# A change to a kernel

A Trainium2 kernel in raw Bass. Each change is traced through the code before it is run; then its result is given, and at the end why.

## The kernel

This version passes the check below. Parts that the changes do not touch are left out, as marked.

~~~python
from contextlib import ExitStack
import math
import concourse.bass as bass
from concourse import mybir
F32 = mybir.dt.float32
F32R = mybir.dt.float32r
I32 = mybir.dt.int32
U32 = mybir.dt.uint32
ALU = mybir.AluOpType
ACT = mybir.ActivationFunctionType
AX_X = mybir.AxisListType.X
P = 128
BANK = 512
MAGIC = 12582912.0
LN2_HI, LN2_LO = 0.693145751953125, 1.42860682030941723e-6
TWO_PI = (6.28125, 0.0019350051879882812, 3.0199157663446e-07)
BIG = 3.0e38
def resid_stack_kernel(nc, x, lengths, languages, labels, codebook, log_dt, C_ri, log_A_real, A_imag, D_skip,
                       W1, Wr, A_lang, B_lang, W2, A_lab, B_lab, W3, scale_log, A3_lora, B3_lora, out):
    B, H, L = x.shape
    N = A_imag.shape[1]
    NC = L // P
    E, R, _ = A_lang.shape
    ER = E * R
    NL, _, RL = A_lab.shape
    LR = NL * RL
    R3 = A3_lora.shape[0]
    K_CODES = codebook.shape[0]
    HB = 2
    TILES = H // HB
    SPAN = 32
    LOWC = ER + E + LR
    C_H, C_LOG, C_LOW = L, L + ER, L + ER + E
    MW = L + LOWC
    EW = L + ER
    KP = 2 * P
    PARTS = P // SPAN
    MULT = SPAN + 2 * PARTS + 2
    assert (B, N, ER, LR, HB * B, L // SPAN) == (64, 64, 128, 160, P, SPAN)
    MT = EW // P
    kpad = nc.dram_tensor("kpad", [H, 2, KP], F32, kind="Internal").ap()
    cursor = [(nc.sbuf_base + 31) // 32 * 32]
    def place(name, shape, dt, at=None):
        off = cursor[0] if at is None else at
        size = 4 * math.prod(shape[1:])
        t = nc.alloc_sbuf_tensor_at(name, shape, dt, offset=off)
        cursor[0] = off + (size + 31) // 32 * 32
        return t
    QUARTERS = 4
    QO = L // QUARTERS
    QT_TILES = QO // P
    QCOLS = QT_TILES * L
    ident = place("ident", [P, P], F32)
    iota = place("iota", [P, K_CODES], F32)
# ... lines 55 to 65 left out
    region_carry = cursor[0]
# ... lines 67 to 73 left out
    cursor[0] = after_lowrank
    Bw3 = place("Bw3", [P, NC, 3 * RL], F32)
    A3 = [place("A3a", [P, NC, QO], F32)]
    region_q = cursor[0]
# ... lines 78 to 82 left out
    cb = place("cb", [P, K_CODES], F32)
# ... lines 84 to 89 left out
    scale3 = place("scale3", [P, NC, NC], F32)
    inv_scale3 = place("inv_scale3", [P, NC, NC], F32)
    assert cursor[0] <= nc.sbuf_usable_end, cursor[0]
    E1 = place("E1", [P, NC, EW], F32, at=region_m)
    A2 = place("A2", [P, NC, L], F32)
    LA = place("LA", [P, NC, NL, RL], F32)
    W2s = place("W2s", [P, 2, L], F32)
    B3s = place("B3s", [2 * R3, L], F32R)
    A3hh = place("A3hh", [2 * R3, L], F32R)
    A3lo = place("A3lo", [2 * R3, L], F32R)
    assert cursor[0] <= region_carry, (cursor[0], region_carry)
# ... lines 101 to 107 stand in the diff
    C_U, C_W, C_CHUNK = slice(SPAN, SPAN + PARTS), slice(SPAN + PARTS, SPAN + 2 * PARTS), SPAN + 2 * PARTS
    theta = place("theta", [P, H, MULT], F32, at=region_q)
    turns = place("turns", [P, H, MULT], F32)
    rem = place("rem", [P, H, MULT], F32)
# ... lines 112 to 116 left out
    assert cursor[0] <= region_q + 4 * (5 * QCOLS + 2 * 1024)
    Kh = place("Kh", [H, P], F32R)
    Kl = place("Kl", [H, P], F32R)
    assert cursor[0] <= region_q + 4 * (5 * QCOLS + 2 * 1024)
# ... lines 121 to 133 stand in the diff
    len_i = place("len_i", [P, B], I32)
    len_f = place("len_f", [P, B], F32)
    ids_i = place("ids_i", [P, 2], I32)
    ids_f = place("ids_f", [P, 2], F32)
# ... lines 138 to 141 left out
    codesT = place("codesT", [K_CODES, 3, P], F32)
    sel = place("sel", [K_CODES, K_CODES], F32)
    assert cursor[0] <= region_carry + 4 * NC * EW
    CB = NC * B
    SB = CB - B
# ... lines 147 to 150 left out
    QB = place("QB", [P, HB, PARTS, SPAN], F32, at=at_quant3)
# ... lines 152 to 167 left out
    SL_ROWS = NC // HB
# ... lines 169 to 176 left out
    low3 = place("low3", [P, 3, RL], F32)
    lowTs = place("lowTs", [3 * RL, P], F32R)
    assert cursor[0] <= region_lowrank + 4 * NC * QO, (cursor[0], region_lowrank)
    with ExitStack() as ctx:
        bank = [ctx.enter_context(nc.psum_tensor(f"bank{n}", [P, BANK], F32)) for n in range(8)]
# ... lines 182 to 195 stand in the diff
        kf_ready, kh_ready, kl_ready = sem("kf_ready"), sem("kh_ready"), sem("kl_ready")
        b3_hi, b3_lo = sem("b3_hi"), sem("b3_lo")
        quant_init, quant_done, v_used = sem("quant_init"), sem("quant_done"), sem("v_used")
        qt_full, qt_free, a3_ready = sem("qt_full"), sem("qt_free"), sem("a3_ready")
        m_full, m_taken, m_lo, lowrank_hi, lowrank_lo = sem("m_full"), sem("m_taken"), sem("m_lo"), sem("lowrank_hi"), sem("lowrank_lo")
        passed = {e: sem(f"waits_passed_{e}") for e in ("dve", "pool")}
        def hold(eng, name):
# ... lines 203 to 221 stand in the diff
        M_LAST = mno["m", LAST_Q, 0]
        def m_bank(n):
            return bank[2 + n % 6 if n < M_LAST else 4 + n % 4]
        def m_before(n):
            return max([k + 1 for k in range(n) if m_bank(k) is m_bank(n)], default=0)
        def stage(j):
            return bank[jobno[j] % 2]
        def m_parts(q, mt):
            cols = slice(q * QO, (q + 1) * QO)
# ... lines 231 to 244 left out
        def load_toep(i):
            for k in range(PARTS):
                src = bass.AP(kpad.tensor, HB * i * 2 * KP + P - SPAN * k - SPAN + 1, [[1, SPAN], [KP, 2 * HB], [1, P]])
# ... lines 248 to 265 left out
        with nc.Block() as block:
            @block.sync
            def _(sp):
# ... lines 269 to 272 left out
                def load_q(i):
                    sp.wait_ge(xq_done, HB * i)
                    load_x(i, X, x_loaded)
                def load_T(i):
                    sp.wait_ge(xT_done, HB * i)
                    load_x(i, XT, xt_loaded)
# ... lines 279 to 311 stand in the diff
                sp.wait_ge(consts_ready, 1)
                sp.dma_start(kpad[:, :, 0:P], zpad[:, :, :]).then_inc(kpad_stored, 16)
                sp.dma_start(Drow[:, :], D_skip.rearrange("(a h) -> a h", a=1)).then_inc(ld_d, 16)
                for it in range(NC):
                    sp.dma_start(LA[:, it, :, :], A_lab[:, it * P:(it + 1) * P, :].rearrange("l i r -> i l r")).then_inc(ld_la, 16)
# ... lines 317 to 354 left out
            def _(pool):
# ... lines 356 to 386 left out
                def step(ins):
                    n_step[0] += 1
                    ins.then_inc(pool_step, 1)
                    pool.wait_ge(pool_step, n_step[0])
# ... lines 391 to 398 left out
                pool.affine_select(out=ident[:, :], in_=ident[:, :], compare_op=ALU.not_equal, fill=1.0, base=0,
                                   pattern=[[-1, P]], channel_multiplier=1).then_inc(consts_ready, 1)
                pool.wait_ge(consts_ready, 1)
                def finish_quarter(q):
                    for t in range(QT_TILES):
                        pool.wait_ge(v_used, QT_TILES * q + t + 1)
# ... lines 405 to 430 stand in the diff
                    if j == ("lap", MT - 1):
                        pool.wait_ge(lowrank_hi, 3)
                        pool.tensor_tensor(Ml[:, :, C_H:C_LOW], AT[:, :, :], Mh[:, :, C_H:C_LOW].bitcast(F32), ALU.subtract).then_inc(lowrank_lo, 1)
                        pool.tensor_tensor(Ml[:, :, C_LOW:MW], LAp[:, 0:NC, :], Mh[:, :, C_LOW:MW].bitcast(F32), ALU.subtract).then_inc(lowrank_lo, 1)
                        pool.tensor_tensor(BLl[:, :], LAp[:, NC, :], BLh[:, :].bitcast(F32), ALU.subtract).then_inc(lowrank_lo, 1)
# ... lines 436 to 441 left out
                    elif name == "m":
                        q, mt = which
                        n = mno[j]
                        pool.wait_ge(m_taken, n + 1)
                        rows, hi, lo = m_parts(q, mt)
                        if mt == MT:
                            rows = slice(2 * RL, 3 * RL)
                            lo = hi = hi[2 * RL:3 * RL, :]
                            pool.wait_ge(m_lo, n)
                            pool.wait_ge(a3_ready, QT_TILES * min(q + 2, QUARTERS))
# ... lines 452 to 458 stand in the diff
                            expand_b(0, first=True)
                            pool.wait_ge(qb_step, Q_STEPS)
                        elif j == ("m", LAST_Q, 4):
                            pool.wait_ge(tab_out, 1)
                            expand_c(None, Q_STEPS)
# ... lines 464 to 481 left out
            def _(pe):
                def state_transpose(i, first=False):
# ... lines 484 to 486 left out
                    for hh in range(HB):
                        last = pe.transpose(psZ[0][:, hh * P:(hh + 1) * P], QB[:, hh, :, :].rearrange("p k r -> p (k r)"), ident[:, :])
                    last.then_inc(bT_done, 1)
                def chunk_states(i, hh, first=False):
# ... lines 491 to 495 left out
                    for n, (w, p) in enumerate(PARTS3):
                        last = pe.matmul(psZ[hh][:, 0:SB].rearrange("p (c b) -> p c b", b=B), (Bh, Bl)[w][:, hh, :],
# ... lines 498 to 535 left out
                def low_gated(i):
                    pe.wait_ge(hgTl_done, i + 1)
                    for n, (a, b) in enumerate(((hgTh, BLh), (hgTh, BLl), (hgTl, BLh))):
                        last = pe.matmul(psL[:, ER + E:LOWC], a[:, :], b[:, :], start=False, stop=(n == 2), skip_group_check=True)
# ... lines 540 to 547 left out
                def low_out(i):
                    pe.wait_ge(lowTl_done, i + 1)
                    for nh in range(2):
                        last = pe.matmul(psO[nh][:, :], lowTs[:, :], R2s[:, nh * BANK:(nh + 1) * BANK], start=False, stop=True)
# ... lines 552 to 575 left out
                pe.wait_ge(consts_ready, 1)
                def several(j, count, one):
                    if jobno[j] >= 2:
                        pe.wait_ge(stage_free, jobno[j] - 1)
                    for n in range(count):
                        last = one(stage(j), n)
# ... lines 582 to 590 stand in the diff
                        pe.wait_ge(b3_lo, 2)
                        pe.wait_ge(a3_pad, 1)
                    o = (q * QT_TILES + t) * P
                    cols = slice(half * BANK, (half + 1) * BANK)
                    factors = ((B3s[:, o:o + P], A3hh[:, cols]), (B3s[:, o:o + P], A3lo[:, cols]))
                    several(("delta", q, n), 2, lambda ps, m: pe.matmul(ps[:, :], *factors[m], start=(m == 0), stop=(m == 1)))
                def w2t(ot, half):
# ... lines 598 to 601 left out
                def codes_t():
                    pe.wait_ge(places_ready, 1)
                    src = (cbw[:, 3, :], tau[:, 0:K_CODES], cb[:, :])
                    several(("codesT",), 3, lambda ps, n: pe.transpose(ps[0:K_CODES, n * P:(n + 1) * P], src[n], ident[:, :]))
                def codes():
# ... lines 607 to 609 left out
                def nat4_t():
                    pe.wait_ge(nat4_ready, 1)
                    several(("nat4",), 4, lambda ps, n: pe.transpose(ps[:, n * H:(n + 1) * H], nat4[:, n, :], ident[0:H, 0:H]))
                def at(g):
                    if g == 0:
                        pe.wait_ge(ld_rank, 48)
                    several(("at", g), 4, lambda ps, n: pe.transpose(
# ... lines 617 to 632 stand in the diff
                                             start=(it == 0), stop=(it == NC - 1))
                    last.then_inc(qt_full, 1)
                def lap(mt):
                    if mt == 0:
                        pe.wait_ge(ld_la, 16 * NC)
# ... lines 638 to 640 left out
                def a3(q, n):
# ... lines 642 to 645 left out
                def kern():
# ... lines 647 to 649 left out
                    for h in range(H):
                        last = pe.matmul(bank[2][0:SPAN, PARTS * h:PARTS * (h + 1)], Vt[:, h, :], X1T[:, h, 0:PARTS], start=True, stop=True)
                    last.then_inc(kern_full, 1)
                def kern_transpose():
                    pe.wait_ge(kf_ready, 1)
                    for k in range(PARTS):
                        last = pe.transpose(bank[3][0:H, k * SPAN:(k + 1) * SPAN], Kt[:, k, :], ident[0:SPAN, 0:SPAN])
                    last.then_inc(kernT_full, 1)
                def m(q, mt):
                    n = mno[("m", q, mt)]
                    if mt == 0:
                        pe.wait_ge(stage_free, jobno[("a3", q, 3)] + 1)
                        pe.wait_ge(a3_ready, QT_TILES * (q + 1))
                        if q == 0:
                            pe.wait_ge(qt_free, NC)
                            pe.wait_ge(bw_ready, 3)
                    if m_before(n):
                        pe.wait_ge(m_taken, m_before(n))
                    rows = 3 * RL if mt == MT else P
                    for kt in range(NC):
# ... lines 670 to 676 stand in the diff
                    do[name](*which)
                    if j == ("m", LAST_Q, 4):
                        state_transpose(0, first=True)
                    elif j == ("m", LAST_Q, 5):
# ... lines 681 to 703 left out
            def _(act):
                def x_hi(i, hh, first=False):
# ... lines 706 to 708 left out
                    cols = slice(hh * B, (hh + 1) * B)
# ... lines 710 to 785 left out
                def step(ins):
                    n_step[0] += 1
                    ins.then_inc(act_step, 1)
                    act.wait_ge(act_step, n_step[0])
                def take(j, out, in_, scale=1.0):
                    act.wait_ge(stage_full, jobno[j] + 1)
                    act.activation(out, in_, ACT.Copy, scale=scale).then_inc(stage_free, 1)
                def sines(k):
                    act.wait_ge(tab_rem, k + 1)
                    rows = slice(k * HH, (k + 1) * HH)
# ... lines 796 to 802 left out
                def state_columns():
# ... lines 804 to 808 left out
                    for hh, rows in enumerate((lo_n, hi_n)):
                        for n, (t, scale) in enumerate(((pow_r, 1.0), (pow_i, 1.0), (pow_i, -1.0))):
                            last = act.activation(coef[rows, :, :, n], t[rows, hh:H:HB, C_CHUNK:MULT], ACT.Copy, scale=scale)
                    last.then_inc(cols_ready, 1)
                def kernel_rows():
# ... lines 814 to 819 stand in the diff
                    step(act.activation(nat[:, 4, :], nat[:, 3, :], ACT.Sin, scale=0.5))
                    step(act.activation(nat[:, 5, :], nat[:, 3, :], ACT.Abs))
                    act.activation(nat[:, 6, :], nat[:, 5, :], ACT.Sin, bias=half_pi[0:H, 0:1], scale=-0.5).then_inc(nat_sin, 1)
                def init_quarter(q):
                    act.activation(qq[q][:, :, :].rearrange("p t k -> p (t k)"), cb[:, 0:1].to_broadcast([P, QCOLS]), ACT.Copy).then_inc(quant_init, 1)
# ... lines 825 to 849 stand in the diff
                        take(j, tabs[:, :, :], stage(j)[:, 0:4 * H].rearrange("p (q h) -> p q h", q=4))
                    elif name == "at":
                        g = which[0]
                        take(j, AT[:, 4 * g:4 * g + 4, 0:ER], stage(j)[:, :].rearrange("p (c e) -> p c e", c=4))
                    elif name == "wrt":
                        take(j, AT[:, :, ER:ER + E], stage(j)[:, 0:NC * E].rearrange("p (c e) -> p c e", c=NC))
                    elif name == "qt":
                        kt = which[0]
                        if kt == 2:
                            act.wait_ge(bw_ready, 3)
                            act.wait_ge(kpad_stored, 16)
                            act.wait_ge(early_done, 1)
                        s = 2 + 3 * (kt % 2)
                        act.wait_ge(qt_full, kt + 1)
# ... lines 864 to 871 stand in the diff
                        if mt == MT - 1:
                            act.wait_ge(stage_free, jobno[j] + 1)
                            act.activation(Mh[:, :, C_H:C_LOW], AT[:, :, :], ACT.Copy).then_inc(lowrank_hi, 1)
                            act.activation(Mh[:, :, C_LOW:MW], LAp[:, 0:NC, :], ACT.Copy).then_inc(lowrank_hi, 1)
                            act.activation(BLh[:, :], LAp[:, NC, :], ACT.Copy).then_inc(lowrank_hi, 1)
# ... lines 877 to 881 left out
                    else:
                        q, mt = which
                        n = mno[j]
                        rows, hi, _ = m_parts(q, mt)
                        act.wait_ge(m_full, n + 1)
                        act.activation(hi, m_bank(n)[rows, 0:QO], ACT.Copy)
                        if n == 0:
                            act.wait_ge(lowrank_lo, 3)
# ... lines 890 to 898 stand in the diff
                        elif j == ("m", LAST_Q, 3):
                            for hh in range(HB):
                                x_hi(0, hh, first=True)
# ... lines 902 to 932 left out
            def _(dve):
# ... lines 934 to 958 left out
                LEVELS = ((0, ODD, BEFORE_ODD), (1, slice(3, 4), slice(1, 2)), (1, slice(5, 6), slice(3, 4)), (0, EVEN, BEFORE_EVEN))
# ... lines 960 to 992 left out
                    def step(ins):
                        done[0] += 1
                        ins.then_inc(gate_step, 1)
                        dve.wait_ge(gate_step, GATE_STEPS * i + done[0])
# ... lines 997 to 1074 left out
                def step(ins):
                    n_step[0] += 1
                    ins.then_inc(dve_step, 1)
                    dve.wait_ge(dve_step, n_step[0])
                def exp_to(dst, src, rows, w):
                    t = [ex[0:rows, n, 0:w] for n in range(6)]
                    bits = ex_bits[0:rows, 0:w]
                    step(dve.tensor_scalar(t[0], src, -87.0, 88.0, ALU.max, ALU.min))
                    step(dve.tensor_scalar(t[1], t[0], 1.0 / math.log(2.0), MAGIC, ALU.mult, ALU.add))
                    step(dve.tensor_scalar(t[2], t[1], MAGIC, None, ALU.subtract))
                    step(dve.scalar_tensor_tensor(t[3], t[2], -LN2_HI, t[0], ALU.mult, ALU.add))
                    step(dve.scalar_tensor_tensor(t[4], t[2], -LN2_LO, t[3], ALU.mult, ALU.add))
                    step(dve.tensor_scalar(t[5], t[4], 1.0 / math.factorial(7), None, ALU.mult))
                    for n in range(6, 0, -1):
                        step(dve.scalar_tensor_tensor(t[5], t[5], 1.0 / math.factorial(n), t[4], ALU.add, ALU.mult))
                    step(dve.tensor_scalar(t[5], t[5], 1.0, None, ALU.add))
                    step(dve.tensor_scalar(bits, t[2], 127.0, float(1 << 23), ALU.add, ALU.mult))
                    step(dve.tensor_tensor(dst, t[5], bits.bitcast(F32), ALU.mult))
                def reduce_angle(dst, ang, tmp):
                    step(dve.tensor_scalar(tmp, ang, 1.0 / (2 * math.pi), MAGIC, ALU.mult, ALU.add))
                    step(dve.tensor_scalar(tmp, tmp, MAGIC, None, ALU.subtract))
                    step(dve.scalar_tensor_tensor(dst, tmp, -TWO_PI[0], ang, ALU.mult, ALU.add))
                    step(dve.scalar_tensor_tensor(dst, tmp, -TWO_PI[1], dst, ALU.mult, ALU.add))
                    return dve.scalar_tensor_tensor(dst, tmp, -TWO_PI[2], dst, ALU.mult, ALU.add)
# ... lines 1099 to 1126 left out
                dve.tensor_scalar(places, places, 1.0, None, ALU.subtract).then_inc(places_ready, 1)
                for n, (lo_part, raw, hi_part) in enumerate(((B3s[R3:2 * R3, :], B3raw[R3:2 * R3, :], B3s[R3:2 * R3, :]),
                                                             (A3lo[0:R3, :], A3raw[0:R3, :], A3hh[0:R3, :]))):
                    dve.wait_ge(b3_hi, n + 1)
                    dve.tensor_tensor(lo_part, raw, hi_part.bitcast(F32), ALU.subtract).then_inc(b3_lo, 1)
# ... lines 1132 to 1191 stand in the diff
                step(dve.tensor_copy(held[:, 0:1], cb[:, 0:1]))
                step(dve.tensor_copy(held[:, 1:K_CODES], kept_code[:, 0:K_CODES - 1]))
                step(dve.tensor_tensor(kept_code, kept_code, held, ALU.subtract))
                rise = kept_code
                n_kept = dve.value_load(n_steps[0:1, 0:1], min_val=0, max_val=K_CODES - 1)
                CH = step_t.shape[2]
# ... lines 1198 to 1200 left out
                def rise_from(k, at, vf, qf, first):
# ... lines 1202 to 1208 left out
                    for c in range(n_ch):
                        cols = slice(c * CH, (c + 1) * CH)
                        dve.wait_ge(dve_step, at + c + 1)
                        dve.tensor_tensor(qf[:, cols], qf[:, cols], step_t[:, c, :], ALU.add).then_inc(dve_step, 1)
                per = 2 * n_ch
                groups = QT_TILES * NC
                for q in range(QUARTERS):
                    tiles = slice(q * QT_TILES, (q + 1) * QT_TILES)
                    vf, df, qf = (t[:, :, :].rearrange("p t k -> p (t k)") for t in (vq, dq[q % 2], qq[q]))
# ... lines 1218 to 1223 stand in the diff
                        step(dve.tensor_tensor(vq[:, t, :], vq[:, t, :], dq[q % 2][:, t, :], ALU.add))
                    step(dve.tensor_tensor(vg, vg, inv_g, ALU.mult))
                    dve.wait_ge(quant_init, q + 1)
                    base = n_step[0]
# ... lines 1228 to 1255 left out
                def angles(half):
                    rows = slice(half * HH, (half + 1) * HH)
# ... lines 1258 to 1343 left out
    shape = inputs["x"].shape
# ... lines 1345 to 1348 left out
~~~

## The check

Each version is built for the chip and then run in the instruction-level simulator with its race detector on. The run must end, and the outputs must be finite and agree with the reference within bounds. A version can fail by a data race, a semaphore race, a deadlock, NaN or inf, wrong values, a read of memory that it has not written, or a refusal by the build. The simulator fills memory that was never written with NaN and refuses most reads of bytes that still belong to an earlier tile. The race detector takes semaphore waits and drains, with what follows from them, as order. Queue order serves between TensorE's matmuls and transposes, except in the row-tile case below; on another engine it does not order a compute instruction's write after an earlier compute instruction's read, whatever the distance. It also counts as data races, when nothing orders them, two engines on one PSUM bank and 32-partition quadrant, reads included; two matmuls from different row tiles of one tiling mode into one bank and quadrant; and two Pool instructions in which different Q7 cores both read or both write the same 16 partitions, the cores being counted from each operand's start partition. A wait on an engine's compute instruction covers its earlier compute instructions. Most reads of SBUF or PSUM bytes last written under another tensor's name are refused, padding included.

## Change 1, to the kernel above

~~~diff
--- before.py
+++ after.py
@@ -101,7 +101,9 @@
     A3.append(place("A3b", [P, NC, QO], F32, at=region_lowrank))
     m32 = place("m32", [P, 2, QO], F32)
     assert cursor[0] <= after_lowrank
-    B3n = place("B3n", [P, NC, 2, R3], F32, at=region_q + 4 * (5 * QCOLS + 2 * 1024))
+    B3n = place("B3n", [P, NC, R3], F32, at=region_q + 4 * (5 * QCOLS + 2 * 1024))
+    nat = place("nat", [H, 16, N], F32)
+    assert cursor[0] <= region_q + 4 * (6 * QCOLS + 2 * 1024)
     B3raw = place("B3raw", [2 * R3, L], F32, at=region_q + 4 * (6 * QCOLS + 2 * 1024))
     A3raw = place("A3raw", [2 * R3, L], F32)
     HH = H // 2
@@ -121,13 +123,15 @@
     at_turns, at_expo = region_q + 4 * H * MULT, region_q + 12 * H * MULT
     toep = place("toep", [P, HB, 2, P], F32R, at=at_turns)
     Vt = place("Vt", [P, H, SPAN], F32, at=region_q - 4 * NC * QO)
-    nat = place("nat", [H, 16, N], F32, at=region_carry + 4 * 2 * EW)
-    logs = place("logs", [H, 1 + N], F32)
+    logs = place("logs", [H, 1 + N], F32, at=region_q + 4 * (6 * QCOLS + 2 * 1024))
     exps = place("exps", [H, 1 + N], F32)
     c_in = place("c_in", [H, N, 2], F32)
     nat4 = place("nat4", [H, 4, 2 * N], F32)
-    ex = place("ex", [P, 6, H + 1], F32)
-    ex_bits = place("ex_bits", [P, H + 1], I32)
+    nx = place("nx", [H, 7, 1 + N], F32)
+    nx_bits = place("nx_bits", [H, 1 + N], I32)
+    assert cursor[0] <= region_q + 4 * (7 * QCOLS + 2 * 1024)
+    ex = place("ex", [P, 6, NC * NC], F32, at=region_carry + 4 * 2 * EW)
+    ex_bits = place("ex_bits", [P, NC * NC], I32)
     A_nat = place("A_nat", [P, L], F32)
     Wr_nat = place("Wr_nat", [E, L], F32)
     BwIn = place("BwIn", [P, NC, RL], F32)
@@ -182,14 +186,15 @@
         def sem(name):
             return ctx.enter_context(nc.semaphore(name))
         ld_kgen, ld_codes, ld_ids, ld_d = sem("ld_kgen"), sem("ld_codes"), sem("ld_ids"), sem("ld_d")
-        ld_b3, ld_rank, ld_w1, ld_blang, ld_la = sem("ld_b3"), sem("ld_rank"), sem("ld_w1"), sem("ld_blang"), sem("ld_la")
+        ld_b3, ld_a3, ld_rank, ld_blang, ld_la = sem("ld_b3"), sem("ld_a3"), sem("ld_rank"), sem("ld_blang"), sem("ld_la")
+        ld_w1 = [sem(f"ld_w1_block{it}") for it in range(NC)]
         ld_w2, ld_w3 = [sem("ld_w2a"), sem("ld_w2b")], [sem(f"ld_w3_tile{t}") for t in range(QT_TILES)]
         kpad_stored = sem("kpad_stored")
         consts_ready, pool_step, bw_ready, e1_ready, a2_ready = (
             sem("consts_ready"), sem("pool_step"), sem("bw_ready"), sem("e1_ready"), sem("a2_ready"))
         dve_step, act_step, stage_full, stage_free = sem("dve_step"), sem("act_step"), sem("stage_full"), sem("stage_free")
         places_ready, sel_ready, early_done = sem("places_ready"), sem("sel_ready"), sem("early_done")
-        nat_rem, nat_sin, nat4_ready = sem("nat_rem"), sem("nat_sin"), sem("nat4_ready")
+        nat_rem, nat_sin, nat_den, nat_inv, nat4_ready = sem("nat_rem"), sem("nat_sin"), sem("nat_den"), sem("nat_inv"), sem("nat4_ready")
         tab_rem, tab_sin, tab_pow, tab_out = sem("tab_rem"), sem("tab_sin"), sem("tab_pow"), sem("tab_out")
         exp_ready, exp_done, cols_ready, a3_pad = sem("exp_ready"), sem("exp_done"), sem("cols_ready"), sem("a3_pad")
         kern_full, kern_taken, kernT_full = sem("kern_full"), sem("kern_taken"), sem("kernT_full")
@@ -203,19 +208,19 @@
             eng.sem_inc(passed[name], 1)
         def deltas(q):
             return [("delta", q, n) for n in range(2 * QT_TILES)]
-        order = [("b3t", 0), ("b3t", 1), ("codesT",)] + deltas(0) + [("w2t", 0, 0), ("w2t", 0, 1)]
-        between = {0: [("codes",)], 1: [("nat4",), ("at", 0), ("at", 1), ("wrt",)], 2: deltas(1), 5: deltas(2), NC - 1: deltas(3)}
+        order = [("b3t", 0), ("b3t", 1), ("w2t", 0, 0), ("w2t", 0, 1), ("qt0", 0), ("codesT",)] + deltas(0) + [("qt0", 1), ("codes",)]
+        between = {1: [("at", 0), ("at", 1), ("wrt",)], 2: deltas(1), 4: [("nat4",)], 5: deltas(2)}
         for kt in range(NC):
             if kt + 1 < NC:
                 order += [("w2t", kt + 1, 0), ("w2t", kt + 1, 1)]
             order += [("qt", kt)] + between.get(kt, [])
-        order += [("a3", 0, n) for n in range(4)] + [("lap", mt) for mt in range(MT)]
+        order += [("a3", 0, n) for n in range(4)] + [("lap", mt) for mt in range(MT)] + deltas(3)
         for q in range(QUARTERS):
             for mt in range(MT + 1):
                 order += [("m", q, mt)]
-                if q + 1 < QUARTERS and mt in (2, 4, 6, 8):
-                    order += [("a3", q + 1, mt // 2 - 1)]
-        jobs = [j for j in order if j[0] not in ("qt", "m")]
+                if q + 1 < QUARTERS and mt in (3, 5, 7, 8):
+                    order += [("a3", q + 1, (3, 5, 7, 8).index(mt))]
+        jobs = [j for j in order if j[0] not in ("qt0", "qt", "m")]
         jobno = {j: n for n, j in enumerate(jobs)}
         mno = {j: n for n, j in enumerate(j for j in order if j[0] == "m")}
         LAST_Q = QUARTERS - 1
@@ -279,33 +284,33 @@
                 def load_within(i):
                     sp.wait_ge(t0_done, HB * i)
                     load_toep(i)
-                for n in range(2):
-                    sp.dma_start(B3n[:, :, n, :], B3_lora.rearrange("(t p) r -> p t r", p=P)).then_inc(ld_b3, 16)
-                    sp.dma_start(A3raw[n * R3:(n + 1) * R3, :], A3_lora).then_inc(ld_b3, 16)
-                sp.dma_start(cb[:, :], bass.AP(codebook.tensor, 0, [[0, P], [1, K_CODES]])).then_inc(ld_codes, 16)
-                sp.dma_start(scale3[:, :, :], scale_log.rearrange("(t p) g a -> p t (g a)", p=P)).then_inc(ld_codes, 16)
-                sp.dma_start(logs[:, 0:1], log_dt.rearrange("(h a) -> h a", a=1)).then_inc(ld_kgen, 16)
-                sp.dma_start(logs[:, 1:1 + N], log_A_real).then_inc(ld_kgen, 16)
-                sp.dma_start(nat[:, 0, :], A_imag).then_inc(ld_kgen, 16)
-                sp.dma_start(c_in[:, :, :], C_ri).then_inc(ld_kgen, 16)
-                for ot in range(NC):
-                    sp.dma_start(E1[:, ot, 0:L], W1[ot * P:(ot + 1) * P, :]).then_inc(ld_w1, 16)
                 def load_w2(ot):
                     sp.dma_start(W2s[:, ot % 2, :], W2[ot * P:(ot + 1) * P, :]).then_inc(ld_w2[ot % 2], 16)
                 def load_w3(q, t):
                     sp.dma_start(vq[:, t, :], W3[q * QO + t * P:q * QO + (t + 1) * P, :]).then_inc(ld_w3[t], 16)
+                sp.dma_start(B3n[:, :, :], B3_lora.rearrange("(p t) r -> p t r", t=NC)).then_inc(ld_b3, 16)
+                sp.dma_start(cb[:, :], bass.AP(codebook.tensor, 0, [[0, P], [1, K_CODES]])).then_inc(ld_codes, 16)
                 load_w2(0)
-                load_w2(1)
-                for it in range(NC):
-                    sp.dma_start(E1[:, it, L:EW].rearrange("p (e r) -> p e r", e=E),
-                                 B_lang[:, it * P:(it + 1) * P, :].rearrange("e o r -> o e r")).then_inc(ld_blang, 16)
+                for n in range(2):
+                    sp.dma_start(A3raw[n * R3:(n + 1) * R3, :], A3_lora).then_inc(ld_a3, 16)
+                sp.dma_start(scale3[:, :, :], scale_log.rearrange("(t p) g a -> p t (g a)", p=P)).then_inc(ld_codes, 16)
                 for t in range(QT_TILES):
                     load_w3(0, t)
+                load_w2(1)
                 sp.dma_start(len_i[:, :], bass.AP(lengths.tensor, 0, [[0, P], [1, B]])).then_inc(ld_ids, 16)
                 for hh in range(HB):
                     rows = slice(hh * B, (hh + 1) * B)
                     sp.dma_start(ids_i[rows, 0:1], languages.rearrange("(b a) -> b a", a=1)).then_inc(ld_ids, 16)
                     sp.dma_start(ids_i[rows, 1:2], labels.rearrange("(b a) -> b a", a=1)).then_inc(ld_ids, 16)
+                for it in range(NC):
+                    sp.dma_start(E1[:, it, L:EW].rearrange("p (e r) -> p e r", e=E),
+                                 B_lang[:, it * P:(it + 1) * P, :].rearrange("e o r -> o e r")).then_inc(ld_blang, 16)
+                sp.wait_ge(b3_lo, 2)
+                sp.wait_ge(a3_pad, 1)
+                sp.dma_start(logs[:, 0:1], log_dt.rearrange("(h a) -> h a", a=1)).then_inc(ld_kgen, 16)
+                sp.dma_start(logs[:, 1:1 + N], log_A_real).then_inc(ld_kgen, 16)
+                sp.dma_start(nat[:, 0, :], A_imag).then_inc(ld_kgen, 16)
+                sp.dma_start(c_in[:, :, :], C_ri).then_inc(ld_kgen, 16)
                 sp.dma_start(A_nat[:, :], A_lang.rearrange("e r d -> (e r) d")).then_inc(ld_rank, 16)
                 sp.dma_start(Wr_nat[:, :], Wr).then_inc(ld_rank, 16)
                 sp.dma_start(BwIn[:, :, :], B_lab.rearrange("(t p) r -> p t r", p=P)).then_inc(ld_rank, 16)
@@ -405,26 +410,125 @@
                         rounded = qq[q][:, t, :].rearrange("p (g k) -> p g k", g=NC)
                         step(pool.tensor_tensor(rounded, rounded, scale3[:, q * QT_TILES + t, :].unsqueeze(2).broadcast_to([P, NC, P]), ALU.mult))
                     pool.tensor_tensor(qq[q][:, :, :], qq[q][:, :, :], dq[q % 2][:, :, :], ALU.add).then_inc(quant_done, 1)
-                pool.wait_ge(ld_b3, 64)
-                pool.tensor_tensor(A3lo[R3:, :], A3raw[R3:, :], A3raw[R3:, :], ALU.subtract).then_inc(a3_pad, 1)
-                pool.wait_ge(a3_pad, 1)
-                pool.wait_ge(ld_w1, 16 * NC)
-                for it in range(NC):
+                def madd(out, a, scale, b):
+                    step(pool.tensor_scalar(nx[:, 6, 0:out.shape[1]], a, scale, None, ALU.mult))
+                    step(pool.tensor_tensor(out, nx[:, 6, 0:out.shape[1]], b, ALU.add))
+                def exp_to(dst, src, w):
+                    t = [nx[:, n, 0:w] for n in range(6)]
+                    bits = nx_bits[:, 0:w]
+                    step(pool.tensor_scalar(t[0], src, -87.0, 88.0, ALU.max, ALU.min))
+                    step(pool.tensor_scalar(t[1], t[0], 1.0 / math.log(2.0), MAGIC, ALU.mult, ALU.add))
+                    step(pool.tensor_scalar(t[2], t[1], MAGIC, None, ALU.subtract))
+                    madd(t[3], t[2], -LN2_HI, t[0])
+                    madd(t[4], t[2], -LN2_LO, t[3])
+                    step(pool.tensor_scalar(t[5], t[4], 1.0 / math.factorial(7), None, ALU.mult))
+                    for n in range(6, 0, -1):
+                        step(pool.tensor_scalar(t[5], t[5], 1.0 / math.factorial(n), None, ALU.add))
+                        step(pool.tensor_tensor(t[5], t[5], t[4], ALU.mult))
+                    step(pool.tensor_scalar(t[5], t[5], 1.0, None, ALU.add))
+                    step(pool.tensor_scalar(bits, t[2], 127.0, float(1 << 23), ALU.add, ALU.mult))
+                    step(pool.tensor_tensor(dst, t[5], bits.bitcast(F32), ALU.mult))
+                dt, eA, Aim = exps[:, 0:1], exps[:, 1:1 + N], nat[:, 0, :]
+                dtA_re, dtA_im = nat[:, 1, :], nat[:, 2, :]
+                Er, Ei, Cr, Ci = nat[:, 9, :], nat[:, 10, :], c_in[:, :, 0], c_in[:, :, 1]
+                num_r, num_i, t0, t1, den = (nat[:, k, :] for k in (11, 12, 13, 14, 15))
+                inv = nat[:, 7, :]
+                def nat_angles():
+                    pool.wait_ge(ld_kgen, 64)
+                    exp_to(exps[:, :], logs[:, :], 1 + N)
+                    step(pool.tensor_scalar(dtA_re, eA, dt, -1.0, ALU.mult, ALU.mult))
+                    step(pool.tensor_scalar(dtA_im, Aim, dt, None, ALU.mult))
+                    rem_n, turn_n = nat[:, 3, :], nat[:, 7, :]
+                    step(pool.tensor_scalar(turn_n, dtA_im, 1.0 / (2 * math.pi), MAGIC, ALU.mult, ALU.add))
+                    step(pool.tensor_scalar(turn_n, turn_n, MAGIC, None, ALU.subtract))
+                    madd(rem_n, turn_n, -TWO_PI[0], dtA_im)
+                    madd(rem_n, turn_n, -TWO_PI[1], rem_n)
+                    step(pool.tensor_scalar(turn_n, turn_n, -TWO_PI[2], None, ALU.mult))
+                    pool.tensor_tensor(rem_n, rem_n, turn_n, ALU.add).then_inc(nat_rem, 1)
+                    pool.wait_ge(nat_rem, 1)
+                def nat_step():
+                    sh, ch, mag = nat[:, 4, :], nat[:, 6, :], nat[:, 8, :]
+                    exp_to(mag, dtA_re, N)
+                    pool.wait_ge(nat_sin, 1)
+                    step(pool.tensor_tensor(Er, sh, sh, ALU.mult))
+                    step(pool.tensor_scalar(Er, Er, -2.0, 1.0, ALU.mult, ALU.add))
+                    step(pool.tensor_tensor(Er, Er, mag, ALU.mult))
+                    step(pool.tensor_scalar(Er, Er, 1.0, None, ALU.subtract))
+                    step(pool.tensor_tensor(Ei, sh, ch, ALU.mult))
+                    step(pool.tensor_scalar(Ei, Ei, 2.0, None, ALU.mult))
+                    step(pool.tensor_tensor(Ei, Ei, mag, ALU.mult))
+                def nat_products():
+                    step(pool.tensor_tensor(t0, Cr, Er, ALU.mult))
+                    step(pool.tensor_tensor(t1, Ci, Ei, ALU.mult))
+                    step(pool.tensor_tensor(num_r, t0, t1, ALU.subtract))
+                    step(pool.tensor_tensor(t0, Cr, Ei, ALU.mult))
+                    step(pool.tensor_tensor(t1, Ci, Er, ALU.mult))
+                    step(pool.tensor_tensor(num_i, t0, t1, ALU.add))
+                    step(pool.tensor_tensor(t0, eA, eA, ALU.mult))
+                    step(pool.tensor_tensor(t1, Aim, Aim, ALU.mult))
+                    pool.tensor_tensor(den, t0, t1, ALU.add).then_inc(nat_den, 1)
+                def nat_columns():
+                    lo_n, hi_n = slice(0, N), slice(N, 2 * N)
+                    pool.wait_ge(nat_inv, 1)
+                    for s in range(2):
+                        cols = slice(s * N, (s + 1) * N)
+                        step(pool.tensor_copy(nat4[:, 0, cols], dtA_re))
+                        step(pool.tensor_copy(nat4[:, 1, cols], dtA_im))
+                    step(pool.tensor_tensor(t0, num_i, Aim, ALU.mult))
+                    step(pool.tensor_tensor(t1, num_r, eA, ALU.mult))
+                    step(pool.tensor_tensor(t0, t0, t1, ALU.subtract))
+                    step(pool.tensor_scalar(t0, t0, 2.0, None, ALU.mult))
+                    step(pool.tensor_tensor(t0, t0, inv, ALU.mult))
+                    step(pool.tensor_copy(nat4[:, 2, lo_n], t0))
+                    step(pool.tensor_scalar(nat4[:, 3, hi_n], t0, -1.0, None, ALU.mult))
+                    step(pool.tensor_tensor(t0, num_r, Aim, ALU.mult))
+                    step(pool.tensor_tensor(t1, num_i, eA, ALU.mult))
+                    step(pool.tensor_tensor(t0, t0, t1, ALU.add))
+                    step(pool.tensor_scalar(t0, t0, 2.0, None, ALU.mult))
+                    step(pool.tensor_tensor(t0, t0, inv, ALU.mult))
+                    step(pool.tensor_copy(nat4[:, 3, lo_n], t0))
+                    pool.tensor_copy(nat4[:, 2, hi_n], t0).then_inc(nat4_ready, 1)
+                    pool.wait_ge(nat4_ready, 1)
+                def e1_diagonal(it):
+                    pool.wait_ge(ld_w1[it], 16)
                     d = E1[:, it, it * P:(it + 1) * P]
                     pool.tensor_tensor(d, d, ident[:, :], ALU.add).then_inc(e1_ready, 1)
-                for it in range(NC):
+                def a2_diagonal(it):
                     pool.wait_ge(stage_free, jobno[("w2t", it, it // 4)] + 1)
                     d = A2[:, it, it * P:(it + 1) * P]
                     pool.tensor_tensor(d, d, ident[:, :], ALU.add).then_inc(a2_ready, 1)
-                    if it == 0:
-                        pool.wait_ge(ld_blang, 16 * NC)
-                        pool.tensor_scalar(E1[:, :, L:EW], E1[:, :, L:EW], 2.0, None, ALU.mult).then_inc(e1_ready, 1)
-                    if it == 1:
-                        pool.wait_ge(ld_rank, 48)
-                        for n in range(3):
-                            pool.tensor_scalar(Bw3[:, :, n * RL:(n + 1) * RL], BwIn[:, :, :], 0.5, None, ALU.mult).then_inc(bw_ready, 1)
-                    if it == NC - 3:
-                        finish_quarter(0)
+                e1_diagonal(0)
+                e1_diagonal(1)
+                pool.wait_ge(e1_ready, 2)
+                pool.wait_ge(ld_a3, 32)
+                pool.tensor_tensor(A3lo[R3:, :], A3raw[R3:, :], A3raw[R3:, :], ALU.subtract).then_inc(a3_pad, 1)
+                pool.wait_ge(a3_pad, 1)
+                a2_diagonal(0)
+                for it in range(2, NC):
+                    e1_diagonal(it)
+                pool.wait_ge(ld_blang, 16 * NC)
+                pool.tensor_scalar(E1[:, :, L:EW], E1[:, :, L:EW], 2.0, None, ALU.mult).then_inc(e1_ready, 1)
+                a2_diagonal(1)
+                pool.wait_ge(e1_ready, NC + 1)
+                pool.wait_ge(a2_ready, 2)
+                nat_angles()
+                a2_diagonal(2)
+                pool.wait_ge(ld_rank, 48)
+                for n in range(3):
+                    pool.tensor_scalar(Bw3[:, :, n * RL:(n + 1) * RL], BwIn[:, :, :], 0.5, None, ALU.mult).then_inc(bw_ready, 1)
+                pool.wait_ge(bw_ready, 3)
+                nat_step()
+                a2_diagonal(3)
+                pool.wait_ge(a2_ready, 4)
+                nat_products()
+                pool.wait_ge(nat_den, 1)
+                a2_diagonal(4)
+                pool.wait_ge(a2_ready, 5)
+                nat_columns()
+                a2_diagonal(5)
+                finish_quarter(0)
+                a2_diagonal(6)
+                a2_diagonal(7)
                 finish_quarter(1)
                 for j in order:
                     name, *which = j
@@ -452,7 +556,7 @@
                         pool.tensor_tensor(lo, m32[rows, n % 2, :], hi.bitcast(F32), ALU.subtract).then_inc(m_lo, 1)
                         if mt == MT:
                             pool.wait_ge(m_lo, n + 1)
-                        if j == ("m", 0, 4):
+                        if j == ("m", 0, 8):
                             finish_quarter(2)
                         if j == ("m", LAST_Q, 2):
                             pool.wait_ge(cols_ready, 1)
@@ -582,9 +686,9 @@
                     last.then_inc(stage_full, 1)
                 def b3t(g):
                     if g == 0:
-                        pe.wait_ge(ld_b3, 64)
+                        pe.wait_ge(ld_b3, 16)
                     several(("b3t", g), 4, lambda ps, n: pe.transpose(
-                        ps[0:2 * R3, n * P:(n + 1) * P], B3n[:, 4 * g + n, :, :].rearrange("p n r -> p (n r)"), ident[:, :]))
+                        ps[0:R3, n * P:(n + 1) * P], B3n[:, 4 * g + n, :], ident[:, :]))
                 def delta(q, n):
                     t, half = n // 2, n % 2
                     if q == 0 and n == 0:
@@ -617,16 +721,24 @@
                         ps[:, n * P:(n + 1) * P], A_nat[:, (4 * g + n) * P:(4 * g + n + 1) * P], ident[:, :]))
                 def wrt():
                     several(("wrt",), NC, lambda ps, c: pe.transpose(ps[:, c * E:(c + 1) * E], Wr_nat[:, c * P:(c + 1) * P], ident[0:E, 0:E]))
+                def qt0(part):
+                    if part == 0:
+                        pe.wait_ge(a2_ready, 1)
+                        pe.wait_ge(stage_free, jobno[("w2t", 0, 1)] + 1)
+                    for it in range(part * NC // 2, (part + 1) * NC // 2):
+                        pe.wait_ge(e1_ready, it + 1)
+                        for n in range(2):
+                            pe.matmul(bank[2 + n][:, :], A2[:, it, 0:P], E1[:, it, n * BANK:(n + 1) * BANK], start=(it == 0), stop=(it == NC - 1))
                 def qt(kt):
-                    if kt == 0:
-                        pe.wait_ge(e1_ready, NC)
                     pe.wait_ge(a2_ready, kt + 1)
                     pe.wait_ge(stage_free, jobno[("w2t", kt, 1)] + 1)
                     if kt >= 2:
                         pe.wait_ge(qt_free, kt - 1)
                     s = 2 + 3 * (kt % 2)
                     for n, (a, b) in enumerate(((0, BANK), (BANK, L), (L, EW))):
-                        if kt == 0 and a == L:
+                        if kt == 0 and a < L:
+                            continue
+                        if kt == 0:
                             pe.wait_ge(e1_ready, NC + 1)
                         for it in range(NC):
                             last = pe.matmul(bank[s + n][:, 0:b - a], A2[:, it, kt * P:(kt + 1) * P], E1[:, it, a:b],
@@ -670,7 +782,7 @@
                         lhs = Bw3[:, kt, :] if mt == MT else QT[:, kt, mt * P:(mt + 1) * P]
                         last = pe.matmul(m_bank(n)[0:rows, 0:QO], lhs, A3[q % 2][:, kt, :], start=(kt == 0), stop=(kt == NC - 1))
                     last.then_inc(m_full, 1)
-                do = dict(b3t=b3t, delta=delta, w2t=w2t, codesT=codes_t, codes=codes, nat4=nat4_t, at=at, wrt=wrt, qt=qt, lap=lap,
+                do = dict(b3t=b3t, delta=delta, w2t=w2t, codesT=codes_t, codes=codes, nat4=nat4_t, at=at, wrt=wrt, qt0=qt0, qt=qt, lap=lap,
                           a3=a3, m=m)
                 for j in order:
                     name, *which = j
@@ -814,6 +926,8 @@
                     act.activation(Vt[lo_n, :, :], pow_r[lo_n, :, 0:SPAN], ACT.Copy)
                     act.activation(Vt[hi_n, :, :], pow_i[hi_n, :, 0:SPAN], ACT.Copy).then_inc(cols_ready, 1)
                 lo_n, hi_n = slice(0, N), slice(N, 2 * N)
+                for it in range(NC):
+                    act.dma_start(E1[:, it, 0:L], W1[it * P:(it + 1) * P, :]).then_inc(ld_w1[it], 16)
                 def nat_sine():
                     act.wait_ge(nat_rem, 1)
                     act.wait_ge(consts_ready, 1)
@@ -825,25 +939,29 @@
                 for j in order:
                     name, *which = j
                     if name == "b3t":
-                        take(j, B3raw[:, which[0] * BANK:(which[0] + 1) * BANK], stage(j)[0:2 * R3, :], scale=0.5)
+                        blocks = slice(4 * which[0], 4 * which[0] + 4)
+                        act.wait_ge(stage_full, jobno[j] + 1)
+                        for rows in (slice(0, R3), slice(R3, 2 * R3)):
+                            last = act.activation(B3raw[rows, :].rearrange("r (p t) -> r t p", t=NC)[:, blocks, :],
+                                                  stage(j)[0:R3, :].rearrange("r (t p) -> r t p", t=4), ACT.Copy, scale=0.5)
+                        last.then_inc(stage_free, 1)
                         if which[0] == 1:
                             act.wait_ge(stage_free, jobno[j] + 1)
                             act.activation(B3s[:, :], B3raw[:, :], ACT.Copy).then_inc(b3_hi, 1)
-                            act.wait_ge(ld_b3, 64)
+                            act.wait_ge(ld_a3, 32)
                             act.activation(A3hh[:, :], A3raw[:, :], ACT.Copy).then_inc(b3_hi, 1)
                     elif name == "delta":
                         q, n = which
                         if n == 0 and q >= 2:
                             act.wait_ge(quant_done, q - 1)
                         take(j, dq[q % 2][:, n // 2, n % 2 * BANK:(n % 2 + 1) * BANK], stage(j)[:, :])
+                        if (q, n) == (0, 2 * QT_TILES - 1):
+                            init_quarter(0)
                     elif name == "w2t":
                         ot, half = which
                         take(j, A2[:, 4 * half:4 * half + 4, ot * P:(ot + 1) * P], stage(j)[:, :].rearrange("p (t k) -> p t k", t=4))
-                        if j == ("w2t", 1, 1):
-                            nat_sine()
                     elif name == "codesT":
                         take(j, codesT[:, :, :], stage(j)[0:K_CODES, 0:3 * P].rearrange("p (n k) -> p n k", n=3))
-                        init_quarter(0)
                     elif name == "codes":
                         take(j, steps[:, :, :], stage(j)[:, 0:2 * K_CODES].rearrange("p (n k) -> p n k", n=2))
                     elif name == "nat4":
@@ -864,8 +982,12 @@
                         act.activation(QT[:, kt, 0:BANK], bank[s][:, :], ACT.Copy)
                         act.activation(QT[:, kt, BANK:L], bank[s + 1][:, :], ACT.Copy)
                         act.activation(QT[:, kt, L:EW], bank[s + 2][:, 0:ER], ACT.Copy).then_inc(qt_free, 1)
-                        if kt in (3, 4, 6):
-                            init_quarter((3, 4, 6).index(kt) + 1)
+                        if kt == 1:
+                            nat_sine()
+                        elif kt in (3, 5, 7):
+                            init_quarter(kt // 2)
+                    elif name == "qt0":
+                        pass
                     elif name == "lap":
                         mt = which[0]
                         take(j, LAp[:, mt, :], stage(j)[:, 0:LR])
@@ -890,9 +1012,9 @@
                         if n >= 2:
                             act.wait_ge(m_lo, n - 1)
                         act.activation(m32[rows, n % 2, :], m_bank(n)[rows, 0:QO], ACT.Copy).then_inc(m_taken, 1)
-                        if j == ("m", 2, 4):
+                        if j == ("m", 2, 5):
                             sines(0)
-                        elif j == ("m", 2, 6):
+                        elif j == ("m", 2, 7):
                             exponentials()
                         elif j == ("m", LAST_Q, 2):
                             state_columns()
@@ -1132,60 +1254,15 @@
                 flat = scale3[:, :, :].rearrange("p t g -> p (t g)")
                 exp_to(flat, flat, P, NC * NC)
                 step(dve.reciprocal(inv_scale3[:, :, :], scale3[:, :, :]))
-                dve.wait_ge(ld_kgen, 64)
-                exp_to(exps[:, :], logs[:, :], H, 1 + N)
-                dt, eA, Aim = exps[:, 0:1], exps[:, 1:1 + N], nat[:, 0, :]
-                step(dve.tensor_scalar(nat[:, 1, :], eA, dt, -1.0, ALU.mult, ALU.mult))
-                step(dve.tensor_scalar(nat[:, 2, :], Aim, dt, None, ALU.mult))
-                dtA_re, dtA_im = nat[:, 1, :], nat[:, 2, :]
-                reduce_angle(nat[:, 3, :], dtA_im, nat[:, 7, :]).then_inc(nat_rem, 1)
-                exp_to(nat[:, 8, :], dtA_re, H, N)
-                dve.wait_ge(stage_free, jobno[("codesT",)] + 1)
-                dve.wait_ge(consts_ready, 1)
-                dve.tensor_scalar(sel[:, :], iota[0:K_CODES, :], codesT[:, 0, 0:1], None, ALU.is_equal).then_inc(sel_ready, 1)
-                dve.wait_ge(nat_sin, 1)
-                sh, ch, mag = nat[:, 4, :], nat[:, 6, :], nat[:, 8, :]
-                step(dve.scalar_tensor_tensor(nat[:, 9, :], sh, -2.0, sh, ALU.mult, ALU.mult))
-                step(dve.scalar_tensor_tensor(nat[:, 9, :], nat[:, 9, :], 1.0, mag, ALU.add, ALU.mult))
-                step(dve.tensor_scalar(nat[:, 9, :], nat[:, 9, :], 1.0, None, ALU.subtract))
-                step(dve.scalar_tensor_tensor(nat[:, 10, :], sh, 2.0, ch, ALU.mult, ALU.mult))
-                step(dve.tensor_tensor(nat[:, 10, :], nat[:, 10, :], mag, ALU.mult))
-                Er, Ei, Cr, Ci = nat[:, 9, :], nat[:, 10, :], c_in[:, :, 0], c_in[:, :, 1]
-                num_r, num_i, t0, t1, t2 = (nat[:, k, :] for k in (11, 12, 13, 14, 15))
-                step(dve.tensor_tensor(t0, Cr, Er, ALU.mult))
-                step(dve.tensor_tensor(t1, Ci, Ei, ALU.mult))
-                step(dve.tensor_tensor(num_r, t0, t1, ALU.subtract))
-                step(dve.tensor_tensor(t0, Cr, Ei, ALU.mult))
-                step(dve.tensor_tensor(t1, Ci, Er, ALU.mult))
-                step(dve.tensor_tensor(num_i, t0, t1, ALU.add))
-                step(dve.tensor_tensor(t0, eA, eA, ALU.mult))
-                step(dve.tensor_tensor(t1, Aim, Aim, ALU.mult))
-                step(dve.tensor_tensor(t0, t0, t1, ALU.add))
-                step(dve.reciprocal(t2, t0))
-                step(dve.tensor_tensor(t0, num_i, Aim, ALU.mult))
-                step(dve.tensor_tensor(t1, num_r, eA, ALU.mult))
-                step(dve.tensor_tensor(t0, t0, t1, ALU.subtract))
-                lo_n, hi_n = slice(0, N), slice(N, 2 * N)
-                step(dve.scalar_tensor_tensor(nat4[:, 2, lo_n], t0, 2.0, t2, ALU.mult, ALU.mult))
-                step(dve.scalar_tensor_tensor(nat4[:, 3, hi_n], t0, -2.0, t2, ALU.mult, ALU.mult))
-                step(dve.tensor_tensor(t0, num_r, Aim, ALU.mult))
-                step(dve.tensor_tensor(t1, num_i, eA, ALU.mult))
-                step(dve.tensor_tensor(t0, t0, t1, ALU.add))
-                step(dve.scalar_tensor_tensor(nat4[:, 3, lo_n], t0, 2.0, t2, ALU.mult, ALU.mult))
-                step(dve.scalar_tensor_tensor(nat4[:, 2, hi_n], t0, 2.0, t2, ALU.mult, ALU.mult))
-                for s in range(2):
-                    cols = slice(s * N, (s + 1) * N)
-                    step(dve.tensor_copy(nat4[:, 0, cols], dtA_re))
-                    last = dve.tensor_copy(nat4[:, 1, cols], dtA_im)
-                    if s == 0:
-                        step(last)
-                last.then_inc(nat4_ready, 1)
                 dve.wait_ge(ld_ids, 80)
                 step(dve.tensor_copy(len_f[:, :], len_i[:, :]))
                 step(dve.tensor_tensor(mask[:, :, :], lidx[:, :, :], len_f[:, :].unsqueeze(1).broadcast_to([P, NC, B]), ALU.is_lt))
                 step(dve.tensor_copy(ids_f[:, :], ids_i[:, :]))
                 step(dve.tensor_scalar(langbias[:, :], iota[:, 0:E], ids_f[:, 0:1], 5.0, ALU.is_equal, ALU.mult))
                 dve.tensor_scalar(labsel[:, :], iota[:, 0:NL], ids_f[:, 1:2], None, ALU.is_equal).then_inc(early_done, 1)
+                dve.wait_ge(stage_free, jobno[("codesT",)] + 1)
+                dve.wait_ge(consts_ready, 1)
+                dve.tensor_scalar(sel[:, :], iota[0:K_CODES, :], codesT[:, 0, 0:1], None, ALU.is_equal).then_inc(sel_ready, 1)
                 dve.wait_ge(stage_free, jobno[("codes",)] + 1)
                 kept_tau, kept_code = steps[:, 0, :], steps[:, 1, :]
                 held = step_t[:, 0, 0:K_CODES]
@@ -1218,6 +1295,9 @@
                     vg, qg = (t[:, :, :].rearrange("p t (g k) -> p (t g) k", g=NC) for t in (vq, qq[q]))
                     inv_g, scale_g = (t[:, tiles, :].rearrange("p t g -> p (t g)").unsqueeze(2).broadcast_to([P, groups, P])
                                       for t in (inv_scale3, scale3))
+                    if q == 1:
+                        dve.wait_ge(nat_den, 1)
+                        dve.reciprocal(nat[:, 7, :], nat[:, 15, :]).then_inc(nat_inv, 1)
                     dve.wait_ge(stage_free, jobno[("delta", q, 2 * QT_TILES - 1)] + 1)
                     for t in range(QT_TILES):
                         dve.wait_ge(ld_w3[t], 16 * (q + 1))
~~~

### Trace

1. Hunks in order.
- Placement: `B3n` shrinks to [P, NC, R3]; `nat` moves behind it; `logs`, `exps`, `c_in`, `nat4`, new `nx`, `nx_bits` start at `B3raw`'s address; `ex` becomes [P, 6, NC*NC].
- Semaphores: new `ld_a3`, eight `ld_w1[it]`, `nat_den`, `nat_inv`.
- `order`: new `qt0` jobs; `nat4` after `qt` 4; `deltas(3)` after `lap`; `a3` at mt 3, 5, 7, 8.
- SP: loads reordered, W1 load removed, kgen loads behind `b3_lo`, `a3_pad`.
- Pool: takes over the nat arithmetic; per-block diagonals; `finish_quarter(2)` at ("m",0,8).
- PE: `b3t` on R3 rows; `qt0` into banks 2, 3; `qt(0)` only bank 4.
- ACT: W1 loads, `b3t` copied twice, `nat_sine` and `init_quarter` moved.
- DVE: nat block removed, `sel` moved, reciprocal at q == 1.

2. Numbers: SPAN = 32 gives L = 1024, NC = 8, EW = 1152, MT = 9, QT_TILES = 2, QCOLS = 2048. Stage jobs: b3t 0-1, w2t0 2-3, codesT 4, delta0 5-8, codes 9, w2t1 10-11, w2t2 12-13, at 14-15, wrt 16, w2t3 17-18, delta1 19-22, w2t4 23-24, w2t5 25-26, nat4 27, w2t6 28-29, delta2 30-33, w2t7 34-35, a3(0) 36-39, lap 40-48, delta3 49-52.

3. Space. `nat` is 4096 bytes, `B3n` 32*R3, together within the 8192 of the assert for R3 up to 128. From `logs`: 288 + 288 + 512 + 2048 + 1824 + 288 = 5248 bytes, under 8192. The DVE call `exp_to(flat, flat, P, NC * NC)` has width 64, the new width of `ex`. Other callers, if any, lie in left-out lines.

4. Can the kgen loads overwrite `B3raw`/`A3raw` while they are read? `logs` through `nx_bits` cover `B3raw` (4096 bytes) and 1152 bytes of `A3raw`. Readers: ACT's two copies (`b3_hi` 1, 2), DVE's subtracts after `dve.wait_ge(b3_hi, n + 1)` (`b3_lo` 2), Pool's pad (`a3_pad`). SP waits `b3_lo` 2 and `a3_pad` 1 before the DMAs; Pool writes `nx` and `exps` only after `ld_kgen` 64. DVE's read of `A3raw` follows `b3_hi` 2, which follows `ld_a3` 32. Those waits close it.

5. `b3t` indices. `B3n[p, t]` is row 8p+t; transpose n gives `ps[r, n*128+p]`; ACT writes `B3raw[r, p*8+t]` for t = 4g+n, so column o holds row o. The second copy reads partitions 0..R3 and writes from partition R3, a new output start; R3 is not printed, and the Trainium skill does not say which starts ScalarE accepts. This stays open as a build risk.

6. `qt0`. Part 0 waits `a2_ready` 1 and `stage_free` 4, so job 2 (blocks 0-3) and job 3 (blocks 4-7) of `A2[:, :, 0:P]` are written. `e1_ready` is incremented by Pool alone: diagonals 0..7 give 1..8, the language scale 9; `it + 1` and `NC + 1` fit. Banks 2, 3 get `start` at it = 0 only; jobs between the parts use banks 0, 1; `qt(0)` starts bank 4 alone. The Trainium skill's page "PSUM — Partial Sum Buffer" says a first matmul clears bits only in its own bank, so the open groups survive. `qt_full` on the last bank-4 matmul covers the earlier ones. No `m` job writes banks 2-7 before `qt_free` 8.

7. Pool's nat chain. Each instruction is followed by `step` or its own semaphore wait. `nat_products` overwrites `t0`, `t1` after stepped reads. `nat[:, 7, :]` is Pool's `turn_n`, finished at `nat_rem`; DVE writes it after `nat_den`; Pool reads it after `nat_inv`. ACT's writes of slots 4-6 follow `nat_rem` and precede `nat_sin`. `nat4[:, 2]`, `[:, 3]` get the same four values as before; Er = (1 - 2sh²)·mag - 1 matches. Operands are SBUF only. New for Pool is the fp32-to-I32 `tensor_scalar` into `bits`; the Trainium skill does not say whether Pool refuses it. The value (k+127)·2^23 is an exact integer in fp32.

8. Q7-core conflicts. Full-height instructions start at partition 0, so each core keeps its partitions. The shifted one, the `A3lo[R3:, :]` pad, has `e1_ready` 2 before and `a3_pad` 1 after. The unwaited `a2_diagonal(5)` precedes `finish_quarter(0)`, partition 0 again, with the same core mapping.

9. Deadlock, early phase. Pool's pad needs `ld_w1[0..1]` (ACT's first instructions) and `ld_a3`. PE `qt0(0)` needs `e1_ready` 4: Pool passes `a2_diagonal(0)` at `stage_free` 3, then diagonals 2, 3. SP stalls at `b3_lo`/`a3_pad`, both reachable without later SP loads; `ld_blang`, `ld_ids`, `ld_codes` (32) are issued before the stall, `ld_rank` (48) after and needed from job 14.

10. Deadlock, nat phase. `nat_angles` needs `a2_ready` 2 (job 10). ACT's `nat_sine` follows `qt` 1, which needs `a2_ready` 2 and job 11. ACT's `bw_ready` 3 at kt = 2 comes after `a2_diagonal(2)` (job 12), before `nat_step`. `nat_step` gets `nat_sin`; `a2_diagonal(3)` needs job 17; `nat_den` follows; `a2_diagonal(4)` needs job 24 (it//4 = 1), reachable through `qt(3)` with `a2_ready` 4. DVE reaches q == 1 after quarter 0, which needs `quant_init` 1 (after job 8) and job 9; it does not need `finish_quarter(0)` in the printed lines. `nat_inv` then releases `nat_columns`, PE's job 27 runs, `a2_diagonal(5)` needs job 26, already done. Job 30's take waits `quant_done` 1: `finish_quarter(0)` follows `a2_diagonal(5)` and needs `v_used` 2. No cycle.

11. Deadlock, late phase. Job 49 waits `quant_done` 2: `finish_quarter(1)` follows `a2_diagonal(7)` (job 35) and needs DVE quarter 1, with delta1 (job 22) and `init_quarter(1)` at kt = 3. `m(0,0)` waits `stage_free` 40 and `a3_ready` 2. `finish_quarter(2)` at ("m",0,8) precedes ("m",0,9), where Pool waits `a3_ready` 4; ("a3",1,3) is issued before it. Where quarter 3 is finished is left out.

12. Does `init_quarter(3)`, now at kt = 7, or `deltas(3)` overwrite anything live? `dq[1]` is rewritten after `quant_done` 2, which ends Pool's read. The addresses of `qq[q]`, `dq` and `step_t` are left out. `nat` lies between offsets 5·QCOLS+2048 and 6·QCOLS+2048 words, where `B3n` stood; if that is `qq[3]`, its write at kt = 7 follows ACT's take of job 27, which follows `nat4_ready`, `nat_inv` and `nat_sin`, so all `nat` and `nat4` accesses are finished. `B3n`'s reads end at job 1. At the old kt = 6 the order would hold as well, job 27 preceding it.

13. Removed waits. `ld_kgen`, `nat_sin` moved to Pool with their readers. `stage_free` for codesT and `consts_ready` moved with `sel`; the earlier `iota` reads by DVE now precede that `consts_ready` wait. Is `iota` ordered? `places_ready` work earlier on DVE lies in left-out lines; independently `dve.wait_ge(b3_hi, 1)` follows job 0's transposes, behind `pe.wait_ge(consts_ready, 1)`. That chain closes it.

14. Weighing. No printed line yields a race, a cycle or a wrong index. Open risks, in order of meeting: a build refusal of the partition-shifted ACT copy or Pool's int conversion, then overlaps with tensors whose placement is left out. The riskiest new access is the kgen DMAs over `B3raw`, closed by `sp.wait_ge(b3_lo, 2)` and `sp.wait_ge(a3_pad, 1)`. The forecast is a pass.

Verdict before the run: it passes the check (chance of passing: 62 in 100).

### Result

The version failed with a data race.

~~~text
RaceCondition: Serialization hazard (Pool instruction with Q7 core 4 reading SBUF partitions 64-79 then Pool instruction with Q7 core 0 reading SBUF partitions 64-79): the earlier instruction is Pool instruction #151 and engine Pool is only synchronized with Pool instructions through #150 when the current instruction issues; two Q7 cores both reading, or both writing, the same 16 SBUF partitions at the same time can corrupt data and hang the Pool engine (seen on trn2 hardware). Make the Pool engine wait for the earlier instruction's completion before it issues the current one.
Earlier instruction:
I-1352 :  PL TensorTensor wait:S[pool_step]>=94 out=[dt.float32@quant2_72_set:[[2048, 128], [1, 2048]]] in=[dt.float32@quant2_72_set:[[2048, 128], [1, 2048]], dt.float32@dq0_67_set:[[2048, 128], [1, 2048]]] op=AluOpType.add  update:S[quant_done]++1
Current instruction:
I-1356 :  PL TensorTensor wait:S[a3_ready]>=4 out=[dt.float32r@R2s_58_set+65536:[[1024, 32], [1, 256]]] in=[dt.float32@m32_92_set+33024:[[512, 32], [1, 256]], dt.float32@R2s_58_set+65536:[[1024, 32], [1, 256]]] op=AluOpType.subtract  update:S[m_lo]++1
~~~

## Trying a fix

The message names two Pool instructions. #151 is the closing add of `finish_quarter(2)`, `quant2` plus `dq0`, which increments `quant_done`; it starts at partition 0, so core 4 reads partitions 64-79. The later one is the `m_lo` subtract of ("m", 0, 9), where `mt == MT` slices rows from `2 * RL`; it starts at partition 64, so core 0 reads them. Its `pool.wait_ge(m_lo, n)` with n = 9 covers only the subtract of ("m", 0, 8). The change moved `finish_quarter(2)` from ("m", 0, 4) to ("m", 0, 8), behind that subtract, and `a3_ready` 4 does not cover #151 either. A repair must make Pool wait for the closing add. Waiting inside `finish_quarter` serves every call of it, and keeps the new schedule.

~~~diff
--- before.py
+++ after.py
@@ -411,4 +411,5 @@
                         step(pool.tensor_tensor(rounded, rounded, scale3[:, q * QT_TILES + t, :].unsqueeze(2).broadcast_to([P, NC, P]), ALU.mult))
                     pool.tensor_tensor(qq[q][:, :, :], qq[q][:, :, :], dq[q % 2][:, :, :], ALU.add).then_inc(quant_done, 1)
+                    pool.wait_ge(quant_done, q + 1)
                 def madd(out, a, scale, b):
                     step(pool.tensor_scalar(nx[:, 6, 0:out.shape[1]], a, scale, None, ALU.mult))
~~~

Each quarter's add raises `quant_done` once, in order, so `q + 1` is reached by the add just issued, and the shifted subtract then follows its completion. The wait depends on no other engine's later work, so it adds no cycle. Pool's later increments come after it and cannot race with it. The printed nat chain and the `A3lo` pad already have their waits. The remaining risk is a fault after ("m", 0, 9) that this one hid, in the late schedule or in left-out placements. Chance of passing: 77 in 100.

The patched version passed the check.

The run confirms that waiting on `quant_done` inside `finish_quarter` removes the reported race, and no second fault showed; the patched version was not run on a chip. Only the wait for quarter 2 answers the message. The try said that `pool.wait_ge(m_lo, n)` covers only the subtract of ("m", 0, 8); it covers that subtract and what precedes it, and the `step` waits carry the order on through #150, so only #151 was open. The waits of quarters 0 and 1 add order that `a2_diagonal(6)` and full-height work do not need.

## Why change 1 failed

The deciding rule comes from the check and the message: two Pool instructions in which different cores both read or both write the same 16 partitions need between them a wait that covers the earlier one, or an explicit drain. Before the change, `pool.wait_ge(m_lo, n)` gave it, because the subtract it waits for stood behind the add.

The Trainium skill's "GPSIMD Engine Reference" agrees that consecutive Pool instructions are no barrier between cores. On trn2 this overlap has been seen to corrupt data and hang the engine; whether the cores meet depends on timing.

The trace in hindsight. Step 8 went wrong: "The shifted one, the `A3lo[R3:, :]` pad" assumed a single Pool instruction that does not start at partition 0. The printed branch `if mt == MT:` with `rows = slice(2 * RL, 3 * RL)` is a second one, fenced by `pool.wait_ge(m_lo, n)` and `pool.wait_ge(m_lo, n + 1)`.

Step 11 stood on the spot, "`finish_quarter(2)` at ("m",0,8) precedes ("m",0,9)", but tested only for deadlock. Listing Pool's order there would have shown the add unwaited. Step 14's "No printed line yields a race" is therefore false.

Step 10 has a slip: job 24 is issued before `qt(3)`, behind `qt(2)` with `a2_ready` 3; no cycle follows. The trace named no second fault; the shifted ACT copy and Pool's int conversion also stand in the patched version and were not refused.

To carry over. When a block of Pool work is moved, compare its instructions with the Pool instructions before and after its new place whose operands start at another partition. Where different cores would both read or both write the same 16 partitions, check that Pool passes a wait covering the earlier instruction, or an explicit drain, before it issues the later one. A wait on a counter covers the instruction whose increment meets it and what is ordered before that, but nothing issued later.
